# A change to a kernel

A Trainium2 kernel in raw Bass. Each change is traced through the code before it is run; then its result is given, and at the end why.

## The inputs

From the reference program:

~~~python
kernel_name = 'mk_gps_d1_gnn_r32_7e6e5c'
~~~

The reference program's inputs, by name, type and shape:

~~~text
x: float32 [3125, 256]
src: int32 [50000]
dst: int32 [50000]
edge_weight: float32 [50000]
L0_gnn_weight: float32 [256, 256]
L0_mix_wq: float32 [256, 256]
L0_mix_bq: float32 [256]
L0_mix_wk: float32 [256, 256]
L0_mix_bk: float32 [256]
L0_mix_wv: float32 [256, 256]
L0_mix_bv: float32 [256]
L0_mix_wo: float32 [256, 256]
L0_mix_bo: float32 [256]
L0_ffn_gamma: float32 [256]
L0_ffn_beta: float32 [256]
L0_ffn_Wr: float32 [256, 8]
L0_ffn_br: float32 [8]
L0_ffn_W1: float32 [8, 256, 512]
L0_ffn_b1: float32 [8, 512]
L0_ffn_W2: float32 [8, 512, 256]
L0_ffn_b2: float32 [8, 256]
~~~

## The kernel

This version passes the check below. Parts that the changes do not touch are left out, as marked.

~~~python
from contextlib import ExitStack
import concourse.bass as bass
from concourse import mybir
F32, F32R, I32, U32 = mybir.dt.float32, mybir.dt.float32r, mybir.dt.int32, mybir.dt.uint32
ALU = mybir.AluOpType
ACT = mybir.ActivationFunctionType
AX = mybir.AxisListType
P = 128
N, D = 3125, 256
T = 125
NT = N // T
E = 50000
J = -(-E // P)
LAST = E - (P - 1) * J
C = 17
CAP = C * P
NB = NT * C
CH = J // C
HEADS, HD = 8, 32
NE, HID = 8, 512
HC = HID // P
KD = D // P
W2T = 2 * T
PAIRS = NT // 2
SUM_EXPERTS = 4
EPS = 1e-5
RSQRT_BITS = 0x5F3759DF
assert CH * C == J and CH % 2 == 1 and NT % 2 == 1 and NT * T == N
def apart(eng, passed):
    eng.sem_inc(passed, 1)
def has(t):
    return not isinstance(t, int) or 0 <= t < NT
def over_tiles(eng, first, lo, hi, last, step):
    for t in range(first, lo):
        step(t, t % 2)
    with eng.Fori(lo // 2, hi // 2) as i:
        step(2 * i, 0)
        step(2 * i + 1, 1)
    for t in range(hi, last):
        step(t, t % 2)
class Steps:
    def __init__(self, eng, sem, before=0):
        self.eng, self.sem, self.before, self.n = eng, sem, before, 0
    def __call__(self, ins, passed=None):
        self.n += 1
        ins.then_inc(self.sem, 1)
        self.eng.wait_ge(self.sem, self.before + self.n)
        if passed is not None:
            apart(self.eng, passed)
def rsqrt(eng, s, v, y, a):
    s(eng.tensor_scalar(y.bitcast(I32), v.bitcast(I32), 1, None, ALU.logical_shift_right))
    s(eng.tensor_scalar(y.bitcast(I32), y.bitcast(I32), -1.0, float(RSQRT_BITS), ALU.mult, ALU.add))
    for _ in range(3):
        s(eng.scalar_tensor_tensor(a, y, -0.5, y, ALU.mult, ALU.mult))
        s(eng.tensor_tensor(a, a, v, ALU.mult))
        s(eng.scalar_tensor_tensor(y, a, 1.5, y, ALU.add, ALU.mult))
RSQRT_STEPS = 11
def build(nc, x, src, dst, edge_weight, w_gnn, wq, bq, wk, bk, wv, bv, wo, bo, gamma, beta, Wr, br,
          W1, b1, W2, b2, out):
    ctx = ExitStack()
    with ctx:
        def sb(name, shape, dt=F32, where=ctx):
            return where.enter_context(nc.sbuf_tensor(name, shape, dt))
        def sem(name):
            return ctx.enter_context(nc.semaphore(name))
        slots = nc.dram_tensor("slots", (P * NB, 4), F32, kind="Internal").ap()
        slots_by_lane = slots.rearrange("(p b) r -> p b r", p=P)
        table = nc.dram_tensor("table", (N, D), F32, kind="Internal").ap()
        mixed = nc.dram_tensor("mixed", (N, D), F32, kind="Internal").ap()
        extra = nc.dram_tensor("extra", (N, D), F32, kind="Internal").ap()
        iota_row = sb("iota_row", [P, T])
        ident = sb("ident", [P, P])
        rec = sb("rec", [P, J, 4])
        over_w = sb("over_w", [P, J])
        over_n = sb("over_n", [P, 1])
        over_any = sb("over_any", [1, 1], I32)
        ones = sb("ones", [P, 1])
        row_now = sb("row_now", [P, 1])
        col_now = sb("col_now", [P, 1], I32)
        src_f = sb("src_f", [P, J])
        with ExitStack() as early:
            src_i = sb("src_i", [P, J], I32, early)
            dst_i = sb("dst_i", [P, J], I32, early)
            weight = sb("weight", [P, J], F32, early)
            tile_i = sb("tile_i", [P, J], I32, early)
            tile_f = sb("tile_f", [P, J], F32, early)
            rest = sb("rest", [P, J], F32, early)
            zeros = sb("zeros", [P, 1700], F32, early)
            mask = sb("mask", [P, NT, J], F32, early)
# ... lines 90 to 93 left out
            before = sb("before", [P, NT], F32, early)
        w1h = sb("w1h", [P, NE, KD, HID], F32R)
        w1l = sb("w1l", [P, NE, KD, HID], F32R)
        w2h = sb("w2h", [P, NE, HC, D], F32R)
        w2l = sb("w2l", [P, NE, HC, D], F32R)
        gamma_s, beta_s = sb("gamma_s", [P, D]), sb("beta_s", [P, D])
        br_s = sb("br_s", [P, NE])
        b1_s = sb("b1_s", [P, NE, HC])
        b2_s = sb("b2_s", [NE, D])
        wr_s = sb("wr_s", [P, KD, NE])
        wr_h = sb("wr_h", [P, KD, NE], F32R)
        wr_l = sb("wr_l", [P, KD, NE], F32R)
        with ExitStack() as mid:
            q_t = sb("q_t", [P, KD, N], F32, mid)
            wq_s, wk_s, wv_s, wo_s, wg_s = (sb(n, [P, KD, D], F32, mid)
                                            for n in ("wq_s", "wk_s", "wv_s", "wo_s", "wg_s"))
            bk_s, bv_s, bo_s = (sb(n, [P, D], F32, mid) for n in ("bk_s", "bv_s", "bo_s"))
            bq_s = sb("bq_s", [P, KD], F32, mid)
            x_in = sb("x_in", [P, 2, D], F32, mid)
            xn = sb("xn", [P, 2, D], F32, mid)
            xn_t = sb("xn_t", [P, 2, KD, T], F32, mid)
            stat1 = sb("stat1", [P, 6], F32, mid)
# ... lines 116 to 127 left out
            attn = xn
            attn_t = sb("attn_t", [P, 2, KD, T], F32, mid)
            mix_out = k_map
            rec_buf = sb("rec_buf", [P, 2, C, 4], F32, mid)
            stage = sb("stage", [P, 2, NE // 4 * D * 2], F32, mid)
        with ExitStack() as between:
            over_acc = sb("over_acc", [P, NT, D], F32, between)
            over_rows = sb("over_rows", [P, D], F32, between)
            hot_now = sb("hot_now", [P, T], F32, between)
        rows = sb("rows", [P, C, D])
        onehot = sb("onehot", [P, C, T])
        slot_rec = sb("slot_rec", [P, 2, C, 4])
        mixed_in = sb("mixed_in", [P, 2, D])
        extra_in = sb("extra_in", [P, 2, D])
        x2 = sb("x2", [P, 2, D])
        z = sb("z", [P, 2, D])
        stat = sb("stat", [P, 2, 6])
        mv = sb("mv", [P, 2, 2])
        rs = sb("rs", [P, 3, 2])
        xf_h = sb("xf_h", [P, KD, W2T], F32R)
        xf_l = sb("xf_l", [P, KD, W2T], F32R)
        h = sb("h", [P, HC, W2T])
        h_h = sb("h_h", [P, 2, HC, W2T], F32R)
        h_l = sb("h_l", [P, 2, HC, W2T], F32R)
# ... lines 152 to 159 left out
        hp = ctx.enter_context(nc.psum_tensor("hp", [P, 2, HC, 256], F32))
        yp = ctx.enter_context(nc.psum_tensor("yp", [P, 2, 2, D], F32))
        agg = ctx.enter_context(nc.psum_tensor("agg", [P, 2, D], F32))
        misc = ctx.enter_context(nc.psum_tensor("misc", [P, 512], F32))
# ... lines 164 to 172 left out
        NK = P + HEADS // KD
# ... lines 174 to 193 left out
        slots_in = [sem(f"slots_in{i}") for i in range(2)]
        rest_in = [sem(f"rest_in{i}") for i in range(2)]
        row_in = [sem(f"row_in{c}") for c in range(C)]
        onehot_set, block_added, x2_set, normed, turned, xf_high, xf_low = map(sem, (
            "onehot_set", "block_added", "x2_set", "normed", "turned", "xf_high",
            "xf_low"))
        (logits_mm, diff_set, tanh_set, gate_set, gate_turned, gate_copied, bias_mm, y_begun,
         hidden_mm, h_set, h_high, h_split, expert_mm, y_added, y_stored) = map(sem, (
             "logits_mm", "diff_set", "tanh_set", "gate_set", "gate_turned", "gate_copied",
             "bias_mm", "y_begun", "hidden_mm", "h_set", "h_high", "h_split", "expert_mm",
             "y_added", "y_stored"))
        stage2_done = sem("stage2_done")
        over_counted, over_mm, over_set = sem("over_counted"), sem("over_mm"), sem("over_set")
        (over_col, over_row, over_hot, over_sum, over_added, over_row_set, over_stored, over_step) = map(sem, (
            "over_col", "over_row", "over_hot", "over_sum", "over_added", "over_row_set", "over_stored",
            "over_step"))
        norm_set, x_biased = sem("norm_set"), sem("x_biased")
        pool_passed, dve_passed, pe_passed = sem("pool_passed"), sem("dve_passed"), sem("pe_passed")
        q_pos_set, k_pos_set = sem("q_pos_set"), sem("k_pos_set")
        wr_split = sem("wr_split")
        block = ctx.enter_context(nc.Block())
        SMALL = 16 * 15
        def when_over(eng):
            eng.wait_ge(over_set, 1)
            return eng.If(eng.value_load(over_any[0:1, 0:1], min_val=0, max_val=1) > 0)
        def over_pool(pool):
            with when_over(pool):
                with pool.Fori(0, J) as j:
                    pool.wait_ge(over_col, j + 1)
                    apart(pool, pool_passed)
                    pool.indirect_dma_start(over_rows[:, :], None, table,
                                            bass.IndirectOffsetOnAxis(ap=col_now[:, 0:1], axis=0)).then_inc(over_row, 16)
        def over_pe(pe):
            with when_over(pe):
                with pe.Fori(0, J) as j:
                    pe.wait_ge(over_row, 16 * (j + 1))
                    apart(pe, pe_passed)
                    with pe.Fori(0, NT) as t:
                        pe.wait_ge(over_hot, j * NT + t + 1)
                        pe.matmul(agg[0:T, 0, :], hot_now[:, :], over_rows[:, :], start=True, stop=True).then_inc(over_sum, 1)
        def over_sp(sp):
            with when_over(sp):
                sp.wait_ge(over_added, NT * J + 1)
                sp.dma_start(extra.rearrange("(t p) n -> p t n", p=T), over_acc[0:T, :, :]).then_inc(over_stored, 16)
                sp.wait_ge(over_stored, 16)
        def over_dve(dve):
            with when_over(dve):
                dve.memset(over_acc[:, :, :], 0.0).then_inc(over_added, 1)
                dve.wait_ge(over_added, 1)
                with dve.Fori(0, J) as j:
                    dve.tensor_copy(col_now[:, :], rec[:, bass.ds(j, 1), 2].bitcast(I32)).then_inc(over_col, 1)
                    dve.tensor_copy(row_now[:, :], src_f[:, bass.ds(j, 1)]).then_inc(over_row_set, 1)
                    dve.wait_ge(over_row_set, j + 1)
                    apart(dve, dve_passed)
                    with dve.Fori(0, NT) as t:
                        q = j * NT + t
                        dve.tensor_scalar(hot_now[:, :], iota_row[:, :], row_now[:, 0:1], over_w[:, bass.ds(j, 1)],
                                          ALU.is_equal, ALU.mult).then_inc(over_hot, 1)
                        dve.wait_ge(over_hot, q + 1)
                        dve.tensor_scalar(row_now[:, :], row_now[:, :], -float(T), None, ALU.add).then_inc(over_step, 1)
                        dve.wait_ge(over_step, q + 1)
                        dve.wait_ge(over_sum, q + 1)
                        dve.tensor_tensor(over_acc[0:T, bass.ds(t, 1), :], over_acc[0:T, bass.ds(t, 1), :],
                                          agg[0:T, 0:1, :], ALU.add).then_inc(over_added, 1)
                        dve.wait_ge(over_added, q + 2)
                        apart(dve, dve_passed)
                dve.wait_ge(over_stored, 16)
        def by_chunk(w):
            return w.rearrange("(k p) n -> p k n", p=P)
        def to_rows(b):
            return b.rearrange("(a n) -> a n", a=1).to_broadcast([P, b.shape[0]])
        @block.sync
        def _(sp):
            sp.wait_ge(pads_set, 3)
            for t, v in ((src_i, src), (dst_i, dst), (weight, edge_weight)):
                sp.dma_start(t[0:P - 1, :], v[0:(P - 1) * J].rearrange("(p j) -> p j", p=P - 1)).then_inc(edges_in, 16)
                sp.dma_start(t[P - 1:P, 0:LAST], v[(P - 1) * J:E].rearrange("(p j) -> p j", p=1)).then_inc(edges_in, 16)
            sp.wait_ge(zeros_set, 1)
            sp.dma_start(slots_by_lane.rearrange("p b r -> p (b r)"), zeros[:, 0:NB * 4]).then_inc(zeros_out, 16)
            for i in range(4):
                w = N * D // T // 4
                sp.dma_start(extra.rearrange("(p a) n -> p (a n)", p=T)[:, i * w:(i + 1) * w],
                             zeros[0:T, 0:w]).then_inc(zeros_out, 16)
            def chunk(c, b, k):
                sp.dma_start(rec_buf[:, b, :, :].rearrange("p c r -> p (c r)"),
                             rec[:, bass.ds(c * C, C), :].rearrange("p c r -> p (c r)"))\
                    .then_inc(chunk_in[b], 16)
            sp.wait_ge(records_set, 1)
            chunk(0, 0, 0)
            chunk(1, 1, 0)
            with sp.Fori(1, CH // 2) as i:
                for b in range(2):
                    sp.wait_ge(chunk_out[b], 16 * C * i)
                    chunk(2 * i + b, b, i)
            sp.wait_ge(chunk_out[0], 16 * C * (CH // 2))
            chunk(CH - 1, 0, CH // 2)
            sp.wait_ge(chunk_out[0], 16 * C * (CH // 2 + 1))
            sp.wait_ge(chunk_out[1], 16 * C * (CH // 2))
            sp.wait_ge(zeros_out, 16 * 5)
            sp.wait_ge(mix_stored[0], 16 * (NT // 2))
            sp.wait_ge(mix_stored[1], 16 * (NT // 2 + 1))
            sp.wait_ge(g_stored, 16 * NT)
            sp.wait_ge(stage2_done, 1)
            over_sp(sp)
            def load(t, b, k, first=False):
                if not first:
                    sp.wait_ge(block_added, (t - 1) * C)
                sp.dma_start(slot_rec[:, b, :, :].rearrange("p c r -> p (c r)"),
                             slots_by_lane[:, bass.ds(t * C, C), :].rearrange("p c r -> p (c r)"))\
                    .then_inc(slots_in[b], 16)
                if not first:
                    sp.wait_ge(x2_set, t - 1)
                sp.dma_start(mixed_in[0:T, b, :], mixed[bass.ds(t * T, T), :]).then_inc(rest_in[b], 16)
                sp.dma_start(extra_in[0:T, b, :], extra[bass.ds(t * T, T), :]).then_inc(rest_in[b], 16)
            def store(p, b):
                sp.dma_start(out[bass.ds((2 * p + b) * T, T), :], y[0:T, b, :]).then_inc(y_stored, 16)
            for t in range(4):
                load(t, t % 2, t // 2, t < 2)
            with sp.Fori(0, PAIRS - 2) as p:
                for b in range(2):
                    load(2 * p + 4 + b, b, p + 2)
                sp.wait_ge(y_added, NE * (p + 1))
                for b in range(2):
                    store(p, b)
            load(NT - 1, 0, PAIRS)
            for p in range(PAIRS - 2, PAIRS):
                sp.wait_ge(y_added, NE * (p + 1))
                for b in range(2):
                    store(p, b)
            sp.wait_ge(y_added, NE * (PAIRS + 1))
            store(PAIRS, 0)
            sp.wait_ge(y_stored, 16 * NT)
        @block.gpsimd
        def _(pool):
            pool.iota(iota_row[:, :], [[1, T]], base=0, channel_multiplier=0,
                      allow_small_or_imprecise_dtypes=True).then_inc(consts_set, 1)
            pool.memset(ident[:, :], 0.0).then_inc(consts_set, 1)
            pool.memset(above[:, :], 1.0).then_inc(consts_set, 1)
            pool.wait_ge(consts_set, 3)
            pool.affine_select(out=ident[:, :], in_=ident[:, :], compare_op=ALU.not_equal, fill=1.0,
                               base=0, pattern=[[-1, P]], channel_multiplier=1).then_inc(consts_set, 1)
            pool.affine_select(out=above[:, :], in_=above[:, :], compare_op=ALU.is_gt, fill=0.0,
                               base=0, pattern=[[1, P]], channel_multiplier=-1).then_inc(consts_set, 1)
            pool.wait_ge(zeros_out, 16 * 5)
            def scatter(b, k):
                pool.wait_ge(chunk_in[b], 16 * (k + 1))
                apart(pool, pool_passed)
                for c in range(C):
                    pool.indirect_dma_start(
                        slots, bass.IndirectOffsetOnAxis(ap=rec_buf[:, b, c, 3:4].bitcast(I32), axis=0),
                        rec_buf[:, b, c, :], None, bounds_check=P * NB - 1, oob_is_err=False)\
                        .then_inc(chunk_out[b], 16)
            with pool.Fori(0, CH // 2) as i:
                for b in range(2):
                    scatter(b, i)
            scatter(0, CH // 2)
            pool.wait_ge(stage2_done, 1)
            pool.wait_ge(g_stored, 16 * NT)
            over_pool(pool)
            def gather(t, b, k, first=False):
                pool.wait_ge(slots_in[b], 16 * (k + 1))
                apart(pool, pool_passed)
                for c in range(C):
                    if not first:
                        pool.wait_ge(block_added, (t - 1) * C + c + 1)
                        apart(pool, pool_passed)
                    pool.indirect_dma_start(
                        rows[:, c, :], None, table,
                        bass.IndirectOffsetOnAxis(ap=slot_rec[:, b, c, 2:3].bitcast(I32), axis=0))\
                        .then_inc(row_in[c], 16)
            gather(0, 0, 0, True)
            gather(1, 1, 0)
            with pool.Fori(1, PAIRS) as p:
                for b in range(2):
                    gather(2 * p + b, b, p)
            gather(NT - 1, 0, PAIRS)
        @block.scalar
        def _(act):
# ... lines 372 to 381 left out
            def load_x(t, b):
                act.dma_start(x_in[0:T, b, :], x[bass.ds(t * T, T), :]).then_inc(x_loaded[b], 16)
            def sweep1(t, b):
# ... lines 385 to 387 left out
                if has(t + 1):
                    act.wait_ge(xn_turned, t + 2)
                    act.activation(xn_t[:, 1 - b, :, :], xn_tp, ACT.Copy).then_inc(xn_t_set, 1)
                act.wait_ge(proj_done, t + 1)
                if not isinstance(t, int) or t:
                    act.wait_ge(g_stored, 16 * t)
                    act.wait_ge(q_set, t)
                for c in range(KD):
                    act.activation(q_exp[:, c, :], q_p[b][:, c, :], ACT.Exp, bias=bq_s[:, c:c + 1]).then_inc(q_exped, 1)
                act.activation(g_out[0:T, :], g_p[0:T, :], ACT.Copy).then_inc(g_copied, 1)
                act.wait_ge(k_zed, t + 1)
                act.activation(k_exp[0:T, :], k_z[0:T, :], ACT.Exp).then_inc(k_exped, 1)
                act.wait_ge(g_copied, t + 1)
                act.dma_start(table[bass.ds(t * T, T), :], g_out[0:T, :]).then_inc(g_stored, 16)
            load_x(0, 0)
            load_x(1, 1)
            act.wait_ge(x_normed, 1)
            load_x(2, 0)
            act.wait_ge(xn_turned, 1)
            act.activation(xn_t[:, 0, :, :], xn_tp, ACT.Copy).then_inc(xn_t_set, 1)
            over_tiles(act, 0, 2, NT - 3, NT, sweep1)
            def stage_in(w, b):
                e = bass.ds(w, 1)
                act.dma_start(stage[:, b, :].rearrange("p (k n) -> p k n", k=(KD, HC)[b]),
                              (W1, W2)[b][e, :, :].rearrange("e (k p) n -> p (e k) n", p=P)).then_inc(split_in[b], 16)
            def sweep2(t, b, split=None):
                if has(t + 2):
                    if not isinstance(t, int) or t >= 0:
                        act.wait_ge(attn_mm, t + 1)
                    act.activation(q_now[:, b, :, :], q_t[:, :, bass.ds((t + 2) * T, T)], ACT.Copy).then_inc(q_copied, 1)
                if has(t):
                    act.wait_ge(attn_turned, t + 1)
                    if not isinstance(t, int) or t >= 2:
                        act.wait_ge(mix_mm, t - 1)
                    act.activation(attn_t[:, b, :, :], xn_tp, ACT.Copy).then_inc(attn_t_set, 1)
                if split is not None:
                    act.wait_ge(split_in[b], 16 * (split + 1))
                    act.activation((w1h, w2h)[b][:, bass.ds(split, 1), :, :].rearrange("p e k n -> p (e k n)"),
                                   stage[:, b, :], ACT.Copy).then_inc(split_high, 1)
                    if not (isinstance(split, int) and split == NE - 1):
                        act.wait_ge(split_low, 2 * split + b + 1)
# ... lines 429 to 448 left out
                sweep2(2 * i + 1, 1, i - 1)
            for t in range(2 * NE, 2 * NE + 2):
                sweep2(t, t % 2, NE - 1)
            for t in range(2 * NE + 2, NT + 1):
                sweep2(t, t % 2)
            act.activation(wr_h[:, :, :], wr_s[:, :, :], ACT.Copy).then_inc(wr_split, 1)
            def halves(p):
                act.wait_ge(turned, p + 1)
                act.activation(xf_h[:, :, :].rearrange("p k n -> p (k n)"), misc[:, 0:KD * W2T], ACT.Copy).then_inc(xf_high, 1)
            def expert(p, e, n):
                x_ = p * NE + e
                for c in range(HC):
                    if c % 2 == 0:
                        act.wait_ge(hidden_mm, 2 * x_ + c // 2 + 1)
                        if e or not isinstance(p, int) or p:
                            act.wait_ge(h_split, 2 * x_ + c // 2 - 1 if e or c else 2 * x_)
                    act.activation(h[:, c, 0:n], hp[:, e % 2, c, 0:n], ACT.Gelu,
                                   bias=b1_s[:, e, c:c + 1]).then_inc(h_set, 1)
            def pair(p, tiles, nxt):
                for e in range(NE):
                    expert(p, e, W2T if tiles == 2 else T + 1)
                    if e == 0:
                        act.wait_ge(diff_set, p + 1)
                        act.activation(share[0:T, 0:tiles, 1:2], share[0:T, 0:tiles, 0:1], ACT.Tanh, scale=0.5).then_inc(tanh_set, 1)
                    if e == 1:
                        act.wait_ge(gate_turned, p + 1)
                        act.activation(gate_t[:, 0:tiles, :], misc[0:NE, 0:tiles * T].rearrange("p (b n) -> p b n", b=tiles), ACT.Copy).then_inc(gate_copied, 1)
                if nxt:
                    halves(p + 1)
            halves(0)
            with act.Fori(0, PAIRS) as p:
                pair(p, 2, 2)
            pair(PAIRS, 1, 0)
        @block.tensor
        def _(pe):
            pe.wait_ge(consts_set, 5)
            pe.wait_ge(totals_done, 1)
            pe.matmul(before_p, above[:, :], totals[:, :], start=True, stop=True).then_inc(before_mm, 1)
            pe.wait_ge(over_counted, 1)
            pe.matmul(over_p, over_n[:, :], ones[:, :], start=True, stop=True).then_inc(over_mm, 1)
            pe.wait_ge(small_in, SMALL)
            def turn_xn(t, b):
                pe.wait_ge(x_normed, t + 1)
                if not isinstance(t, int) or t:
                    pe.wait_ge(xn_t_set, t)
                for c in range(KD):
                    m = pe.transpose(xn_tp[:, c, :], xn[0:T, b, c * P:(c + 1) * P], ident[0:T, 0:T])
                m.then_inc(xn_turned, 1)
            def add_kv(t, b, start=False, stop=False):
                pe.wait_ge(k_set, t + 1)
                pe.wait_ge(v_set, t + 2)
                for c in range(KD):
                    m = pe.matmul(kv_p[c], k_map[0:T, b, c * P:(c + 1) * P], v_one[0:T, b, c, :], start=start, stop=stop,
                                  skip_group_check=True)
                m.then_inc(kv_added, 1)
# ... lines 504 to 546 left out
            pe.wait_ge(kv_ready, 1)
            sweep2(-1, 1)
            over_tiles(pe, 0, 2, NT - 1, NT + 1, sweep2)
            pe.wait_ge(stage2_done, 1)
            over_pe(pe)
            def three(o, lh, ll, rh, rl, start, stop):
                pe.matmul(o, lh, rh, start=start, stop=False)
                pe.matmul(o, lh, rl, start=False, stop=False)
                return pe.matmul(o, ll, rh, start=False, stop=stop)
            def add_block(t, b, c):
                if b == 0 and c == 0 and (not isinstance(t, int) or t):
                    pe.wait_ge(x2_set, t)
                pe.wait_ge(onehot_set, t * C + c + 1)
                pe.wait_ge(row_in[c], 16 * (t + 1))
                m = pe.matmul(agg[0:T, b, :], onehot[:, c, :], rows[:, c, :], start=c == 0, stop=c == C - 1)
                m.then_inc(block_added, 1)
            def turn(p, tiles):
                pe.wait_ge(normed, p + 1)
                if not isinstance(p, int) or p:
                    pe.wait_ge(y_begun, p)
                for b in range(tiles):
                    for k in range(KD):
                        m = pe.transpose(misc[:, (k * 2 + b) * T:(k * 2 + b + 1) * T],
                                         z[0:T, b, k * P:(k + 1) * P], ident[0:T, 0:T])
                m.then_inc(turned, 1)
            def hidden(p, e, n):
                x_ = p * NE + e
                if e >= 2:
                    pe.wait_ge(h_set, HC * (x_ - 1))
                for c in range(HC):
                    for k in range(KD):
                        m = three(hp[:, e % 2, c, 0:n], w1h[:, e, k, c * P:(c + 1) * P], w1l[:, e, k, c * P:(c + 1) * P],
                                  xf_h[:, k, 0:n], xf_l[:, k, 0:n], k == 0, k == KD - 1)
                    if c % 2:
                        m.then_inc(hidden_mm, 1)
            def output(p, e, tiles):
                x_ = p * NE + e
                pe.wait_ge(y_added, x_ - 1 if e else x_)
                for b in range(tiles):
                    for c in range(HC):
                        if b == 0 and c % 2 == 0:
                            pe.wait_ge(h_split, 2 * x_ + c // 2 + 1)
                        m = three(yp[0:T, e % 2, b, :], h_h[:, e % 2, c, b * T:(b + 1) * T], h_l[:, e % 2, c, b * T:(b + 1) * T],
                                  w2h[:, e, c, :], w2l[:, e, c, :], c == 0, c == HC - 1)
                m.then_inc(expert_mm, 1)
            def pair(p, tiles, nxt):
                n = W2T if tiles == 2 else T + 1
                todo = [(b, c) for b in range(nxt) for c in range(C)]
                part = -(-len(todo) // SUM_EXPERTS)
                pe.wait_ge(xf_high, p + 1)
                pe.wait_ge(xf_low, p + 1)
                for b in range(tiles):
                    for k in range(KD):
                        m = three(misc[0:T, b * NE:(b + 1) * NE], xf_h[:, k, b * T:(b + 1) * T], xf_l[:, k, b * T:(b + 1) * T],
                                  wr_h[:, k, :], wr_l[:, k, :], k == 0, k == KD - 1)
                m.then_inc(logits_mm, 1)
                for e in range(NE):
                    hidden(p, e, n)
                    if e == 1:
                        pe.wait_ge(gate_set, p + 1)
                        for b in range(tiles):
                            m = pe.transpose(misc[0:NE, b * T:(b + 1) * T], gate[0:T, b, :], ident[0:T, 0:T])
                        m.then_inc(gate_turned, 1)
                    for b, c in todo[e * part:(e + 1) * part]:
                        add_block(2 * p + 2 + b, b, c)
                    if e == 1:
                        pe.wait_ge(gate_copied, p + 1)
                        for b in range(tiles):
                            m = pe.matmul(misc[0:T, b * D:(b + 1) * D], gate_t[:, b, :], b2_s[:, :], start=True, stop=True)
                        m.then_inc(bias_mm, 1)
                    if e == NE - 1 and nxt:
                        turn(p + 1, nxt)
                    if e:
                        output(p, e - 1, tiles)
                output(p, NE - 1, tiles)
            pe.wait_ge(wr_split, 2)
            pe.wait_ge(split_low, 2 * NE)
            for b in range(2):
                for c in range(C):
                    add_block(b, b, c)
            turn(0, 2)
            with pe.Fori(0, PAIRS - 1) as p:
                pair(p, 2, 2)
            pair(PAIRS - 1, 2, 1)
            pair(PAIRS, 1, 0)
        @block.vector
        def _(dve):
            s = Steps(dve, dve_step)
            dve.memset(src_i[96:P, LAST:J], N - 1).then_inc(pads_set, 1)
# ... lines 636 to 670 left out
            s(dve.tensor_scalar(rank[:, :], rank[:, :], float(CAP), float(2 * P * NB), ALU.is_ge, ALU.mult))
            dve.tensor_tensor(rec[:, :, 3].bitcast(I32), tile_f[:, :], rank[:, :], ALU.add).then_inc(records_set, 1)
            dve.memset(ones[:, :], 1.0)
            dve.tensor_reduce(over_n[:, :], rank[:, :], AX.X, ALU.max).then_inc(over_counted, 1)
            dve.wait_ge(over_mm, 1)
            dve.tensor_scalar(over_any[:, :], over_p, 1.0, None, ALU.min).then_inc(over_set, 1)
            done = s.n
            dve.wait_ge(small_in, SMALL)
            S1 = 2 + RSQRT_STEPS + 1
            def norm_x(t, b, k):
                s = Steps(dve, dve_step, done + t * S1)
                dve.wait_ge(x_loaded[b], 16 * (k + 1))
                s(dve.bn_stats(stat1[0:T, :], x_in[0:T, b, :]), dve_passed)
                s(dve.bn_aggr(mv1[0:T, :], stat1[0:T, :]))
                s(dve.tensor_scalar(rs1[0:T, 0:1], mv1[0:T, 1:2], EPS, None, ALU.add))
                rsqrt(dve, s, rs1[0:T, 0:1], rs1[0:T, 1:2], rs1[0:T, 2:3])
                assert s.n == S1
                if not isinstance(t, int) or t >= 2:
                    dve.wait_ge(xn_turned, t - 1)
                dve.tensor_scalar(xn[0:T, b, :], x_in[0:T, b, :], mv1[0:T, 0:1], rs1[0:T, 1:2], ALU.subtract, ALU.mult).then_inc(x_normed, 1)
            def sweep1(t, b, k=None):
                k = t // 2 if isinstance(t, int) else k
                if has(t + 2):
# ... lines 694 to 708 left out
                dve.wait_ge(k_exped, t + 1)
                dve.tensor_scalar(k_z[0:T, :], k_z[0:T, :], 0.0, None, ALU.max).then_inc(k_pos_set, 1)
                dve.wait_ge(k_pos_set, t + 1)
                dve.scalar_tensor_tensor(k_map[0:T, b, :], k_exp[0:T, :], 1.0, k_z[0:T, :], ALU.min, ALU.add).then_inc(k_set, 1)
# ... lines 713 to 729 left out
            S2 = 1
            def sweep2(t, b, k=None, split=None):
                k = t // 2 if isinstance(t, int) else k
                if has(t + 1):
# ... lines 734 to 750 left out
                if has(t - 1):
                    dve.wait_ge(x_loaded[b], 16 * ((NT + 1) // 2 + k if b == 0 else NT // 2 + k + 1))
                    dve.tensor_tensor(x_in[0:T, b, :], x_in[0:T, b, :], bo_s[0:T, :], ALU.add).then_inc(x_biased, 1)
                    dve.wait_ge(x_biased, t)
# ... lines 755 to 758 left out
                if split is not None:
                    wh, wl = ((w1h, w1l), (w2h, w2l))[b]
                    dve.wait_ge(split_high, 2 * split + b + 1)
                    dve.tensor_tensor(wl[:, bass.ds(split, 1), :, :].rearrange("p e k n -> p (e k n)"), stage[:, b, :],
                                      wh[:, bass.ds(split, 1), :, :].rearrange("p e k n -> p (e k n)").bitcast(F32),
                                      ALU.subtract).then_inc(split_low, 1)
            sweep2(-1, 1)
            for t in range(2):
# ... lines 767 to 774 left out
            done = done + NT * S2
            dve.wait_ge(wr_split, 1)
            dve.tensor_tensor(wr_l[:, :, :], wr_s[:, :, :], wr_h[:, :, :].bitcast(F32), ALU.subtract).then_inc(wr_split, 1)
            dve.wait_ge(mix_stored[0], 16 * (NT // 2))
            dve.wait_ge(mix_stored[1], 16 * (NT // 2 + 1))
            dve.wait_ge(chunk_out[0], 16 * C * (CH // 2 + 1))
            dve.wait_ge(chunk_out[1], 16 * C * (CH // 2))
            dve.memset(mv[:, :, :], 0.0).then_inc(stage2_done, 1)
            over_dve(dve)
            def one_hot(t, b, c, k):
                if c == 0:
                    dve.wait_ge(slots_in[b], 16 * (k + 1))
                if not isinstance(t, int) or t:
                    dve.wait_ge(block_added, (t - 1) * C + c + 1)
                dve.tensor_scalar(onehot[:, c, :], iota_row[:, :], slot_rec[:, b, c, 0:1], slot_rec[:, b, c, 1:2],
                                  ALU.is_equal, ALU.mult).then_inc(onehot_set, 1)
            def norms(p, tiles, s, part):
                def moments(now):
                    for b in range(tiles):
                        m = dve.bn_stats(stat[0:T, b, :], now[0:T, b, :])
                    s(m, dve_passed)
                    for b in range(tiles):
                        m = dve.bn_aggr(mv[0:T, b, :], stat[0:T, b, :])
                    s(m)
                    s(dve.tensor_scalar(rs[0:T, 0, :], mv[0:T, :, 1], EPS, None, ALU.add))
                    rsqrt(dve, s, rs[0:T, 0, :], rs[0:T, 1, :], rs[0:T, 2, :])
                if part == 0:
                    dve.wait_ge(block_added, (2 * p + tiles) * C)
                    for b in range(tiles):
                        dve.wait_ge(rest_in[b], 32 * (p + 1))
                        m = dve.tensor_tensor(z[0:T, b, :], agg[0:T, b, :], extra_in[0:T, b, :], ALU.add)
                    s(m)
                    for b in range(tiles):
                        dve.scalar_tensor_tensor(x2[0:T, b, :], z[0:T, b, :], 0.0, mixed_in[0:T, b, :], ALU.max, ALU.add).then_inc(x2_set, 1)
                    dve.wait_ge(x2_set, 2 * p + tiles)
                    moments(x2)
                if part == 1:
                    for b in range(tiles):
                        m = dve.tensor_scalar(z[0:T, b, :], x2[0:T, b, :], mv[0:T, b, 0:1], rs[0:T, 1, b:b + 1],
                                              ALU.subtract, ALU.mult)
                    s(m)
                    moments(z)
                if part == 2:
                    for b in range(tiles):
                        m = dve.scalar_tensor_tensor(z[0:T, b, :], z[0:T, b, :], mv[0:T, b, 0:1], gamma_s[0:T, :], ALU.subtract, ALU.mult)
                    s(m)
                    for b in range(tiles):
                        m = dve.scalar_tensor_tensor(z[0:T, b, :], z[0:T, b, :], rs[0:T, 1, b:b + 1], beta_s[0:T, :], ALU.mult, ALU.add)
                    m.then_inc(normed, 1)
            def norm_steps(tiles):
                return 1 + 2 * (3 + RSQRT_STEPS) + 2
            def low_halves(p):
                dve.wait_ge(xf_high, p + 1)
                dve.tensor_tensor(xf_l[:, :, :].rearrange("p k n -> p (k n)"), misc[:, 0:KD * W2T],
                                  xf_h[:, :, :].rearrange("p k n -> p (k n)").bitcast(F32), ALU.subtract).then_inc(xf_low, 1)
            ROUTE = 10
            def route(p, tiles, s, part):
                if part == 0:
                    dve.wait_ge(logits_mm, p + 1)
                    s(dve.tensor_tensor(logit[0:T, 0:tiles, :], misc[0:T, 0:tiles * NE].rearrange("p (b e) -> p b e", b=tiles),
                                        br_s[0:T, :].unsqueeze(1).to_broadcast([T, tiles, NE]), ALU.add), dve_passed)
                    for b in range(tiles):
                        m = dve.max(top[0:T, b, :], logit[0:T, b, :])
                    s(m)
                    dve.tensor_tensor(share[0:T, 0:tiles, 0:1], top[0:T, 0:tiles, 0:1], top[0:T, 0:tiles, 1:2],
                                      ALU.subtract).then_inc(diff_set, 1)
                    for b in range(tiles):
                        m = dve.max_index(top_at[0:T, b, :], top[0:T, b, :], logit[0:T, b, :])
                    s(m)
                    s(dve.tensor_copy(top_f[0:T, 0:tiles, 0:2], top_at[0:T, 0:tiles, 0:2]))
                else:
                    dve.wait_ge(tanh_set, p + 1)
                    dve.tensor_scalar(share[0:T, 0:tiles, 2:3], share[0:T, 0:tiles, 1:2], 0.5, 0.5, ALU.mult, ALU.add)
                    s(dve.tensor_scalar(share[0:T, 0:tiles, 3:4], share[0:T, 0:tiles, 1:2], -0.5, 0.5, ALU.mult, ALU.add))
                    for b in range(tiles):
                        m = dve.tensor_scalar(gate[0:T, b, :], iota_row[0:T, 0:NE], top_f[0:T, b, 0:1], share[0:T, b, 2:3],
                                              ALU.is_equal, ALU.mult)
                    s(m)
                    for b in range(tiles):
                        m = dve.tensor_scalar(logit[0:T, b, :], iota_row[0:T, 0:NE], top_f[0:T, b, 1:2], share[0:T, b, 3:4],
                                              ALU.is_equal, ALU.mult)
                    s(m)
                    dve.tensor_tensor(gate[0:T, 0:tiles, :], gate[0:T, 0:tiles, :], logit[0:T, 0:tiles, :], ALU.add).then_inc(gate_set, 1)
                    dve.wait_ge(gate_set, p + 1)
            ROUTE_STEPS = 7
            def split(p, e, n):
                x_ = p * NE + e
                if e >= 2:
                    dve.wait_ge(expert_mm, x_ - 1)
                for g in range(2):
                    r = slice(2 * g, 2 * g + 2)
                    dve.wait_ge(h_set, HC * x_ + 2 * g + 2)
                    dve.tensor_copy(h_h[:, e % 2, r, 0:n], h[:, r, 0:n]).then_inc(h_high, 1)
                    dve.wait_ge(h_high, 2 * x_ + g + 1)
                    dve.tensor_tensor(h_l[:, e % 2, r, 0:n], h[:, r, 0:n], h_h[:, e % 2, r, 0:n].bitcast(F32), ALU.subtract).then_inc(h_split, 1)
            def begin_y(p, tiles):
                dve.wait_ge(bias_mm, p + 1)
                if not isinstance(p, int) or p:
                    dve.wait_ge(y_stored, 16 * 2 * p)
                dve.tensor_tensor(y[0:T, 0:tiles, :], misc[0:T, 0:tiles * D].rearrange("p (b n) -> p b n", b=tiles),
                                  x2[0:T, 0:tiles, :], ALU.add).then_inc(y_begun, 1)
                dve.wait_ge(y_begun, p + 1)
            def add_y(p, e, tiles):
                x_ = p * NE + e
                dve.wait_ge(expert_mm, x_ + 1)
                for b in range(tiles):
                    m = dve.scalar_tensor_tensor(y[0:T, b, :], yp[0:T, e % 2, b, :], gate[0:T, b, e:e + 1], y[0:T, b, :],
                                                 ALU.mult, ALU.add)
                m.then_inc(y_added, 1)
                dve.wait_ge(y_added, x_ + 1)
            def pair(p, tiles, nxt, s):
                n = W2T if tiles == 2 else T + 1
                todo = [(b, c) for b in range(nxt) for c in range(C)]
                part = -(-len(todo) // SUM_EXPERTS)
                for e in range(NE):
                    for b, c in todo[e * part:(e + 1) * part]:
                        one_hot(2 * p + 2 + b, b, c, p + 1)
                    if e == 0:
                        route(p, tiles, s, 0)
                    split(p, e, n)
                    if e == 0:
                        route(p, tiles, s, 1)
                    if e == 1:
                        begin_y(p, tiles)
                    if e:
                        add_y(p, e - 1, tiles)
                    if nxt and e >= SUM_EXPERTS and e < SUM_EXPERTS + 3:
                        norms(p + 1, nxt, s, e - SUM_EXPERTS)
                if nxt:
                    low_halves(p + 1)
                add_y(p, NE - 1, tiles)
            s = Steps(dve, dve_step, done)
            for b in range(2):
                for c in range(C):
                    one_hot(b, b, c, 0)
            for part in range(3):
                norms(0, 2, s, part)
            low_halves(0)
            done = done + s.n
            PER = ROUTE_STEPS + norm_steps(2)
            with dve.Fori(0, PAIRS - 1) as p:
                s = Steps(dve, dve_step, done + p * PER)
                pair(p, 2, 2, s)
                assert s.n == PER, s.n
            done = done + (PAIRS - 1) * PER
            s = Steps(dve, dve_step, done)
            pair(PAIRS - 1, 2, 1, s)
            pair(PAIRS, 1, 0, s)
_INS = ["x", "src", "dst", "edge_weight", "L0_gnn_weight", "L0_mix_wq", "L0_mix_bq", "L0_mix_wk", "L0_mix_bk",
        "L0_mix_wv", "L0_mix_bv", "L0_mix_wo", "L0_mix_bo", "L0_ffn_gamma", "L0_ffn_beta", "L0_ffn_Wr",
        "L0_ffn_br", "L0_ffn_W1", "L0_ffn_b1", "L0_ffn_W2", "L0_ffn_b2"]
def kernel(**inputs):
# ... lines 927 to 932 left out
    for name in _INS:
        a = _np.ascontiguousarray(inputs[name])
        arrays[f"in_{name}"] = a
        args.append(nc.dram_tensor(f"in_{name}", a.shape, _mybir.dt.from_np(a.dtype), kind="ExternalInput").ap())
    args.append(nc.dram_tensor("out_0", (N, D), F32, kind="ExternalOutput").ap())
# ... lines 938 to 941 left out
~~~

## The check

Each version is built for the chip and then run in the instruction-level simulator with its race detector on. The run must end, and the outputs must be finite and agree with the reference within bounds. A version can fail by a data race, a semaphore race, a deadlock, NaN or inf, wrong values, a read of memory that it has not written, or a refusal by the build. The simulator fills memory that was never written with NaN and refuses most reads of bytes that still belong to an earlier tile.

## Change 1, to the kernel above

~~~diff
--- before.py
+++ after.py
@@ -23,6 +23,9 @@
 W2T = 2 * T
 PAIRS = NT // 2
 SUM_EXPERTS = 4
+PART = -(-2 * C // SUM_EXPERTS)
+NORM_FROM = 3
+HIGH = PART
 EPS = 1e-5
 RSQRT_BITS = 0x5F3759DF
 assert CH * C == J and CH % 2 == 1 and NT % 2 == 1 and NT * T == N
@@ -70,14 +73,9 @@
         extra = nc.dram_tensor("extra", (N, D), F32, kind="Internal").ap()
         iota_row = sb("iota_row", [P, T])
         ident = sb("ident", [P, P])
-        rec = sb("rec", [P, J, 4])
-        over_w = sb("over_w", [P, J])
         over_n = sb("over_n", [P, 1])
         over_any = sb("over_any", [1, 1], I32)
         ones = sb("ones", [P, 1])
-        row_now = sb("row_now", [P, 1])
-        col_now = sb("col_now", [P, 1], I32)
-        src_f = sb("src_f", [P, J])
         with ExitStack() as early:
             src_i = sb("src_i", [P, J], I32, early)
             dst_i = sb("dst_i", [P, J], I32, early)
@@ -103,6 +101,12 @@
         wr_s = sb("wr_s", [P, KD, NE])
         wr_h = sb("wr_h", [P, KD, NE], F32R)
         wr_l = sb("wr_l", [P, KD, NE], F32R)
+        edges = ExitStack()
+        rec = sb("rec", [P, J, 4], F32, edges)
+        over_w = sb("over_w", [P, J], F32, edges)
+        row_now = sb("row_now", [P, 1], F32, edges)
+        col_now = sb("col_now", [P, 1], I32, edges)
+        src_f = sb("src_f", [P, J], F32, edges)
         with ExitStack() as mid:
             q_t = sb("q_t", [P, KD, N], F32, mid)
             wq_s, wk_s, wv_s, wo_s, wg_s = (sb(n, [P, KD, D], F32, mid)
@@ -134,8 +138,10 @@
             over_acc = sb("over_acc", [P, NT, D], F32, between)
             over_rows = sb("over_rows", [P, D], F32, between)
             hot_now = sb("hot_now", [P, T], F32, between)
-        rows = sb("rows", [P, C, D])
-        onehot = sb("onehot", [P, C, T])
+        edges.close()
+        rows = sb("rows", [P, C, D], F32R)
+        rows_h = sb("rows_h", [P, HIGH, D], F32R)
+        onehot = sb("onehot", [P, 2, PART, T], F32R)
         slot_rec = sb("slot_rec", [P, 2, C, 4])
         mixed_in = sb("mixed_in", [P, 2, D])
         extra_in = sb("extra_in", [P, 2, D])
@@ -211,6 +217,9 @@
         pool_passed, dve_passed, pe_passed = sem("pool_passed"), sem("dve_passed"), sem("pe_passed")
         q_pos_set, k_pos_set = sem("q_pos_set"), sem("k_pos_set")
         wr_split = sem("wr_split")
+        rows_high, rows_low = sem("rows_high"), sem("rows_low")
+        def part_of(nxt, e):
+            return [(b, c) for b in range(nxt) for c in range(C)][e * PART:(e + 1) * PART], e * PART
         block = ctx.enter_context(nc.Block())
         SMALL = 16 * 15
         def when_over(eng):
@@ -358,7 +367,7 @@
                         pool.wait_ge(block_added, (t - 1) * C + c + 1)
                         apart(pool, pool_passed)
                     pool.indirect_dma_start(
-                        rows[:, c, :], None, table,
+                        rows[:, c, :].bitcast(F32), None, table,
                         bass.IndirectOffsetOnAxis(ap=slot_rec[:, b, c, 2:3].bitcast(I32), axis=0))\
                         .then_inc(row_in[c], 16)
             gather(0, 0, 0, True)
@@ -455,6 +464,15 @@
             def halves(p):
                 act.wait_ge(turned, p + 1)
                 act.activation(xf_h[:, :, :].rearrange("p k n -> p (k n)"), misc[:, 0:KD * W2T], ACT.Copy).then_inc(xf_high, 1)
+            def high_rows(p, nxt, e):
+                blocks, first = part_of(nxt, e)
+                for i, (b, c) in enumerate(blocks):
+                    t, q = 2 * p + b, first + i
+                    if q >= HIGH or not isinstance(p, int) or p:
+                        act.wait_ge(block_added, 2 * p * C + max(q - HIGH + 1, 0))
+                    act.wait_ge(row_in[c], 16 * (t + 1))
+                    act.activation(rows_h[:, q % HIGH, :], rows[:, c, :].bitcast(F32), ACT.Copy,
+                                   scale=slot_rec[:, b, c, 1:2]).then_inc(rows_high, 1)
             def expert(p, e, n):
                 x_ = p * NE + e
                 for c in range(HC):
@@ -464,6 +482,11 @@
                             act.wait_ge(h_split, 2 * x_ + c // 2 - 1 if e or c else 2 * x_)
                     act.activation(h[:, c, 0:n], hp[:, e % 2, c, 0:n], ACT.Gelu,
                                    bias=b1_s[:, e, c:c + 1]).then_inc(h_set, 1)
+                    if c % 2:
+                        if c == 1 and (e >= 2 or not isinstance(p, int) or p):
+                            act.wait_ge(expert_mm, x_ - 1 if e >= 2 else p * NE)
+                        act.wait_ge(h_set, HC * x_ + c + 1)
+                        act.activation(h_h[:, e % 2, c - 1:c + 1, 0:n], h[:, c - 1:c + 1, 0:n], ACT.Copy).then_inc(h_high, 1)
             def pair(p, tiles, nxt):
                 for e in range(NE):
                     expert(p, e, W2T if tiles == 2 else T + 1)
@@ -473,11 +496,18 @@
                     if e == 1:
                         act.wait_ge(gate_turned, p + 1)
                         act.activation(gate_t[:, 0:tiles, :], misc[0:NE, 0:tiles * T].rearrange("p (b n) -> p b n", b=tiles), ACT.Copy).then_inc(gate_copied, 1)
+                    high_rows(p + 1, nxt, e + 1)
                 if nxt:
                     halves(p + 1)
+                if nxt == 2:
+                    high_rows(p + 2, 1, 0)
+            for e in range(NE):
+                high_rows(0, 2, e)
             halves(0)
-            with act.Fori(0, PAIRS) as p:
+            high_rows(1, 2, 0)
+            with act.Fori(0, PAIRS - 1) as p:
                 pair(p, 2, 2)
+            pair(PAIRS - 1, 2, 1)
             pair(PAIRS, 1, 0)
         @block.tensor
         def _(pe):
@@ -553,13 +583,17 @@
                 pe.matmul(o, lh, rh, start=start, stop=False)
                 pe.matmul(o, lh, rl, start=False, stop=False)
                 return pe.matmul(o, ll, rh, start=False, stop=stop)
-            def add_block(t, b, c):
-                if b == 0 and c == 0 and (not isinstance(t, int) or t):
-                    pe.wait_ge(x2_set, t)
-                pe.wait_ge(onehot_set, t * C + c + 1)
-                pe.wait_ge(row_in[c], 16 * (t + 1))
-                m = pe.matmul(agg[0:T, b, :], onehot[:, c, :], rows[:, c, :], start=c == 0, stop=c == C - 1)
-                m.then_inc(block_added, 1)
+            def add_blocks(p, nxt, e):
+                blocks, first = part_of(nxt, e)
+                for i, (b, c) in enumerate(blocks):
+                    t, q = 2 * p + b, first + i
+                    if q == 0 and (not isinstance(p, int) or p):
+                        pe.wait_ge(x2_set, 2 * p)
+                    if i == 0:
+                        pe.wait_ge(onehot_set, SUM_EXPERTS * p + e + 1)
+                    pe.wait_ge(rows_low, t * C + c + 1)
+                    pe.matmul(agg[0:T, b, :], onehot[:, e % 2, i, :], rows_h[:, q % HIGH, :], start=c == 0, stop=False)
+                    pe.matmul(agg[0:T, b, :], onehot[:, e % 2, i, :], rows[:, c, :], start=False, stop=c == C - 1).then_inc(block_added, 1)
             def turn(p, tiles):
                 pe.wait_ge(normed, p + 1)
                 if not isinstance(p, int) or p:
@@ -591,8 +625,6 @@
                 m.then_inc(expert_mm, 1)
             def pair(p, tiles, nxt):
                 n = W2T if tiles == 2 else T + 1
-                todo = [(b, c) for b in range(nxt) for c in range(C)]
-                part = -(-len(todo) // SUM_EXPERTS)
                 pe.wait_ge(xf_high, p + 1)
                 pe.wait_ge(xf_low, p + 1)
                 for b in range(tiles):
@@ -607,23 +639,21 @@
                         for b in range(tiles):
                             m = pe.transpose(misc[0:NE, b * T:(b + 1) * T], gate[0:T, b, :], ident[0:T, 0:T])
                         m.then_inc(gate_turned, 1)
-                    for b, c in todo[e * part:(e + 1) * part]:
-                        add_block(2 * p + 2 + b, b, c)
+                    add_blocks(p + 1, nxt, e)
                     if e == 1:
                         pe.wait_ge(gate_copied, p + 1)
                         for b in range(tiles):
                             m = pe.matmul(misc[0:T, b * D:(b + 1) * D], gate_t[:, b, :], b2_s[:, :], start=True, stop=True)
                         m.then_inc(bias_mm, 1)
-                    if e == NE - 1 and nxt:
-                        turn(p + 1, nxt)
                     if e:
                         output(p, e - 1, tiles)
+                if nxt:
+                    turn(p + 1, nxt)
                 output(p, NE - 1, tiles)
             pe.wait_ge(wr_split, 2)
             pe.wait_ge(split_low, 2 * NE)
-            for b in range(2):
-                for c in range(C):
-                    add_block(b, b, c)
+            for e in range(NE):
+                add_blocks(0, 2, e)
             turn(0, 2)
             with pe.Fori(0, PAIRS - 1) as p:
                 pair(p, 2, 2)
@@ -781,13 +811,24 @@
             dve.wait_ge(chunk_out[1], 16 * C * (CH // 2))
             dve.memset(mv[:, :, :], 0.0).then_inc(stage2_done, 1)
             over_dve(dve)
-            def one_hot(t, b, c, k):
-                if c == 0:
-                    dve.wait_ge(slots_in[b], 16 * (k + 1))
-                if not isinstance(t, int) or t:
-                    dve.wait_ge(block_added, (t - 1) * C + c + 1)
-                dve.tensor_scalar(onehot[:, c, :], iota_row[:, :], slot_rec[:, b, c, 0:1], slot_rec[:, b, c, 1:2],
-                                  ALU.is_equal, ALU.mult).then_inc(onehot_set, 1)
+            def low_rows(p, nxt, e):
+                blocks, first = part_of(nxt, e)
+                for b in sorted({b for b, c in blocks}):
+                    cs = [c for b_, c in blocks if b_ == b]
+                    i, n = blocks.index((b, cs[0])), len(cs)
+                    if cs[0] == 0:
+                        dve.wait_ge(slots_in[b], 16 * (p + 1))
+                    if i == 0 and (e >= 2 or not isinstance(p, int) or p):
+                        dve.wait_ge(block_added, 2 * p * C + max(e - 1, 0) * PART)
+                    m = dve.tensor_tensor(onehot[:, e % 2, i:i + n, :], iota_row[:, :].unsqueeze(1).to_broadcast([P, n, T]),
+                                          slot_rec[:, b, cs[0]:cs[-1] + 1, 0:1].to_broadcast([P, n, T]), ALU.is_equal)
+                if blocks:
+                    m.then_inc(onehot_set, 1)
+                for b, c in blocks:
+                    dve.wait_ge(rows_high, (2 * p + b) * C + c + 1)
+                    dve.scalar_tensor_tensor(rows[:, c, :], rows[:, c, :].bitcast(F32), slot_rec[:, b, c, 1:2],
+                                             rows_h[:, (first + blocks.index((b, c))) % HIGH, :].bitcast(F32),
+                                             ALU.mult, ALU.subtract).then_inc(rows_low, 1)
             def norms(p, tiles, s, part):
                 def moments(now):
                     for b in range(tiles):
@@ -863,8 +904,6 @@
                     dve.wait_ge(expert_mm, x_ - 1)
                 for g in range(2):
                     r = slice(2 * g, 2 * g + 2)
-                    dve.wait_ge(h_set, HC * x_ + 2 * g + 2)
-                    dve.tensor_copy(h_h[:, e % 2, r, 0:n], h[:, r, 0:n]).then_inc(h_high, 1)
                     dve.wait_ge(h_high, 2 * x_ + g + 1)
                     dve.tensor_tensor(h_l[:, e % 2, r, 0:n], h[:, r, 0:n], h_h[:, e % 2, r, 0:n].bitcast(F32), ALU.subtract).then_inc(h_split, 1)
             def begin_y(p, tiles):
@@ -884,32 +923,31 @@
                 dve.wait_ge(y_added, x_ + 1)
             def pair(p, tiles, nxt, s):
                 n = W2T if tiles == 2 else T + 1
-                todo = [(b, c) for b in range(nxt) for c in range(C)]
-                part = -(-len(todo) // SUM_EXPERTS)
                 for e in range(NE):
-                    for b, c in todo[e * part:(e + 1) * part]:
-                        one_hot(2 * p + 2 + b, b, c, p + 1)
                     if e == 0:
                         route(p, tiles, s, 0)
                     split(p, e, n)
                     if e == 0:
                         route(p, tiles, s, 1)
+                    low_rows(p + 1, nxt, e + 1)
                     if e == 1:
                         begin_y(p, tiles)
                     if e:
                         add_y(p, e - 1, tiles)
-                    if nxt and e >= SUM_EXPERTS and e < SUM_EXPERTS + 3:
-                        norms(p + 1, nxt, s, e - SUM_EXPERTS)
+                    if nxt and 0 <= e - NORM_FROM < 3:
+                        norms(p + 1, nxt, s, e - NORM_FROM)
                 if nxt:
                     low_halves(p + 1)
+                if nxt == 2:
+                    low_rows(p + 2, 1, 0)
                 add_y(p, NE - 1, tiles)
             s = Steps(dve, dve_step, done)
-            for b in range(2):
-                for c in range(C):
-                    one_hot(b, b, c, 0)
+            for e in range(NE):
+                low_rows(0, 2, e)
             for part in range(3):
                 norms(0, 2, s, part)
             low_halves(0)
+            low_rows(1, 2, 0)
             done = done + s.n
             PER = ROUTE_STEPS + norm_steps(2)
             with dve.Fori(0, PAIRS - 1) as p:
~~~

### Trace

1. Hunks in order.
   - Constants: `PART = 9`, `NORM_FROM = 3`, `HIGH = 9`.
   - `rec`, `over_w`, `row_now`, `col_now`, `src_f` move to a stack `edges`, opened after `wr_l` and closed after `between`.
   - `rows` becomes F32R; `rows_h` [P,9,256] is new; `onehot` becomes [P,2,9,125] F32R.
   - New semaphores `rows_high`, `rows_low`, and helper `part_of`.
   - The gather writes `rows` through a F32 bitcast.
   - Scalar: new `high_rows`; `h_h` is made inside `expert`; the loop shrinks to 11 trips and two tails.
   - Tensor: `add_blocks` does two matmuls per block into `agg`; `turn` moves behind `output(6)`.
   - Vector: `low_rows` replaces `one_hot`; the `h_h` copy goes; norms run at e=3..5.

2. Space. J=391. The closed stack returns 6256+1564+4+4+1564 = 9392 bytes per partition. The stage-3 growth is 9216 for `rows_h` plus 9000−8500 for `onehot`, 9716 in all, so the net is about 324 bytes. While `mid` is open the same buffers are live as before. The visible stage-3 tensors come to about 204,000 bytes, plus a few KB in the left-out lines, against roughly 212,992; the total cannot be formed exactly, but growth is small.

3. Does `edges` overlay live data? It closes after `mid` and `between`, so the order is last-in first-out. `early` and the weight tensors shift down together, so `rec` lies where `mid` began relative to them. Stage-3 tensors now cover `rec`, `over_w`, `src_f`. Their last readers are the chunk DMAs and `over_dve`. `stage2_done` follows the `chunk_out` waits. On the overflow path SP waits `over_added >= NT*J+1` and then `over_stored` before the first `load`. The gather waits `slots_in`, scalar waits `row_in`, and vector comes after its own `over_dve`. `col_now` is read by a pool DMA whose `over_row` leads through PE's `over_sum` to vector. Every new writer is behind the old readers.

4. Is `slot_rec` ready for scalar, which never waits `slots_in`? `act.wait_ge(row_in[c], 16 * (t + 1))` follows a gather that pool issued after `slots_in[b] >= 16*(k+1)`. The chain is complete. Overwrite: `load(t)` waits `block_added >= (t-1)*C`, and blocks of t−2 need `rows_low`, which needs `rows_high`, so both readers are finished.

5. Slots of `rows_h`. q=9 waits `block_added >= 2pC+1`, and the old user q=0 is done. q=17 waits +9, covering q=8. q=33 waits +25, covering q=24. For q<9 with p>0 the wait is 2pC, all of the previous pair. Vector indexes `(first + index) % HIGH`, PE `q % HIGH`, the same number.

6. Slots of `rows`. The gather of t+1 into c waits for block (t,c). `block_added` now sits on the second matmul, the one that reads `rows`, and PE completes in order. Scalar's read precedes through `rows_high` and `rows_low`. The next `row_in[c]` increment therefore also comes after scalar's wait.

7. Buffers of `onehot`. Parts hold 9, 9, 9, 7 blocks: e=1 is b0 c9..16 and b1 c0; e=3 is b1 c10..16. Writing part e waits 2pC+(e−1)*9 for e≥2, exactly the end of part e−2. For p>0, e=0 or 1 waits 2pC. The slots wait occurs where `cs[0] == 0`, at e=0 and at b=1 of e=1. `onehot_set` gains 4 per pair, and PE waits 4p+e+1. For p=12, nxt=1, parts 0 and 1 have 9 and 8 blocks, values 49 and 50. Closed.

8. Values. The one-hot is now unweighted; high is the rounding of row*w, and low is row*w−high. Empty slots were zeroed, so they gather table row 0 with weight 0 and add zero. In `agg`, b=1's `start=True` clears bits of the shared bank only after b=0's group is complete, since blocks run in order; clearing leaves data alone. This fits the `first_mm` rule of the Trainium skill's PSUM page. The rewrite of `agg` waits `x2_set >= 2p`, after the reads into `z`.

9. `h_h` by scalar. At x=8p+e, e≥2, c=1 waits `expert_mm >= x-1`, so output(x−2) is done. For e<2 and p>0 it waits 8p. `act.wait_ge(h_set, HC * x_ + c + 1)` orders its own Gelu before the copy. Vector reads `h` after `h_high`, and the next Gelu into that half waits `h_split` at 2x−1 or 2x. No uncovered reuse.

10. Is there a cycle in the prologue? Scalar at q=9 needs block 0; PE block 0 needs part 0's one-hot and low row, and vector makes them first. Vector part 2 waits 9 blocks; PE has all inputs of part 0. Then norms, turn, halves, `low_halves`, and part 0 of pair 1: `block_added` 34 and `row_in` 48 come without later work.

11. Cycle in a middle pair p? At e=0 PE adds part 0, prepared at the end of pair p−1. Scalar's part 1 (up to +9) needs only that. Vector route, split, gate precede part 1. At e=1 PE needs `gate_set` (before `low_rows`), then part 1, then `gate_copied`; scalar issues that copy before part 2, which needs up to +18. Vector's `begin_y` after part 2 waits `bias_mm`, which PE reaches. Part 3 is made at e=2, PE adds it at e=3, and norms at vector e=3 come after it. No cycle.

12. Pair end. PE does output(6), then turn(p+1) with `normed` from e=5, then output(7). Scalar's halves and vector's `low_halves` need only turn. Then part 0 of p+2 needs load(2p+4), which SP issues after `y_added >= 8p`, before its wait on 8(p+1). For p=10 that is load(24), after the SP trip that waited 80. Pair 11 then makes part 1 only. `misc` is rewritten by turn after `y_begun`, and logits wait `xf_high` and `xf_low`. Turn also follows hidden(7), so `xf_h` is free for `halves`.

13. Norms at e=3: `x2` was last read in `begin_y` at e=1, and `z` by the previous turn. `rest_in` for p+1 was issued one SP trip earlier. The step count per pair stays `PER`.

14. Operand legality. The broadcast compare has three dimensions and both SBUF inputs start at partition 0. Copy with a [P,1] scale fits the Trainium skill's ScalarE page, which allows a per-partition scale pointer. F32R stationary slices of 125 columns resemble those of `h_h`; the moving width is 256. One question stays: `rows` is also written by a DMA as F32. Every matmul read is preceded by vector's F32R write, so the values are rounded; whether the builder objects to the other writer the Trainium skill does not say.

15. Weighing. No access was found unordered and no wait unreachable. The riskiest new access is the in-place rewrite of `rows`, closed by `pe.wait_ge(rows_low, t * C + c + 1)` and by the gather's wait on `block_added`. Residual risk is a builder refusal over F32R writers or space. The forecast is a pass.

Verdict before the run: it passes the check (chance of passing: 80 in 100).

### Result

The version passed the check.

## Why change 1 passed

A near version deadlocked:

~~~text
DeadlockException: Deadlock detected!
simulate(): machine quiescent with 16 timeline(s) still parked — deadlock:
  The program has branches, so an instruction said to be still to come may never run.
  Core 0: ACT is stuck at I-1502 (Activation, kernel.py:475): row_in0 (Sem148) is 400 and must be >= 416. Everything found on this core that adds to it has run; PL I-847 (DMACopy, kernel.py:370) is the last in program order.
  Core 0: SP is stuck at I-224 (DMACopy, kernel.py:319): y_added (Sem185) is 88 and must be >= 96. DVE I-5459 (TensorScalarPtr, kernel.py:917) would add 1, but comes 6 instructions after I-5450, where DVE is stuck; 15 more instructions would add to it.
[cut]
~~~

From that version to this one (the hunks that bear on the fault; 8 others are left out):

~~~diff
--- before.py
+++ after.py
@@ -499,11 +497,16 @@
                         act.wait_ge(gate_turned, p + 1)
                         act.activation(gate_t[:, 0:tiles, :], misc[0:NE, 0:tiles * T].rearrange("p (b n) -> p b n", b=tiles), ACT.Copy).then_inc(gate_copied, 1)
+                    high_rows(p + 1, nxt, e + 1)
                 if nxt:
                     halves(p + 1)
+                if nxt == 2:
+                    high_rows(p + 2, 1, 0)
             for e in range(NE):
                 high_rows(0, 2, e)
             halves(0)
-            with act.Fori(0, PAIRS) as p:
+            high_rows(1, 2, 0)
+            with act.Fori(0, PAIRS - 1) as p:
                 pair(p, 2, 2)
+            pair(PAIRS - 1, 2, 1)
             pair(PAIRS, 1, 0)
         @block.tensor
~~~

The place where the near version broke is the end of the scalar loop. NT = 25 and PAIRS = 12, so the last pair holds only tile 24, and Pool gathers 25 times: `row_in[0]` ends at 16·25 = 400.

`high_rows(p + 1, nxt, ...)` now waits per tile. The passing lines are `with act.Fori(0, PAIRS - 1) as p:` followed by `pair(PAIRS - 1, 2, 1)`. With p = 11 and nxt = 1, `part_of` yields only b = 0. The prefetch `high_rows(p + 2, 1, 0)` reaches tile 24 at p = 10 and is skipped at p = 11.

The near version kept `act.Fori(0, PAIRS)` with `pair(p, 2, 2)`. Its own call of `high_rows` inside `pair` stands in a hunk left out, and the printed hunk adds the `e + 1` call and the part 0 prefetches as well. For p = 11 with nxt = 2, though, part 1 of the next pair includes (b=1, c=0), so t = 25 and the wait is 16·26 = 416; no other tile asks `row_in0` for 416. The message shows this: `row_in0` is 400, needs 416, and every adder has run. Scalar goes no further, and `y_added` stays at 88 = 8·11 while SP needs 96.

In the kernel before the change the same loop was harmless, because there nxt only guarded `halves(p + 1)`, whose `turned` is also supplied for pair 12.

The deciding rule, that a wait needs enough increments to meet it, follows from the code's counts and the message. Whether the near version's other differing lines would fault alone is not run.

On a chip. No chip run of this version is shown, and a pass in the simulator leaves that open.

The trace in hindsight. The forecast was right. The bearing step is 12, with "pair 11 then makes part 1 only"; step 1 had noted "the loop shrinks to 11 trips and two tails". Neither computed the 400 increments against tile 25's 416, so the scalar tail was covered without naming it as the danger. Recounted and correct: 9392, 9716 and 324 bytes, parts 9/9/9/7, waits 9, 18 and 25, values 49 and 50. The result settles step 2's space doubt, which rested partly on left-out lines, and step 14's doubt about the F32 writer of `rows`, as far as build and simulator go.

To carry over. When a per-tile semaphore wait is added inside a helper that a loop calls with a fixed tile count, compute the last trip's wait against the total increments, especially when the tile count is odd and the engines have different loop tails.
